# A change to a kernel

A Trainium2 kernel in raw Bass. Each change is traced through the code before it is run; then its result is given, and at the end why.

## The inputs

The reference program's inputs, by name, type and shape:

~~~text
L0_attn_hidden_state: float32 [2, 512, 256]
L0_attn_ln_w: float32 [256]
L0_attn_ln_b: float32 [256]
L0_attn_Wk: float32 [256, 256]
L0_attn_Wv: float32 [256, 256]
L0_attn_Wr: float32 [256, 256]
L0_attn_Wo: float32 [256, 256]
L0_attn_mix_k: float32 [256]
L0_attn_mix_v: float32 [256]
L0_attn_mix_r: float32 [256]
L0_attn_time_decay: float32 [256]
L0_attn_current_token_weight: float32 [256]
L0_ffn_router_w: float32 [256, 16]
L0_ffn_router_b: float32 [16]
L0_ffn_expert_w: float32 [256, 256]
L0_ffn_expert_b: float32 [256]
L1_attn_Wq: float32 [256, 256]
L1_attn_Wk: float32 [256, 256]
L1_attn_Wv: float32 [256, 256]
L1_attn_Wb: float32 [256, 16]
L1_attn_Wo: float32 [256, 256]
L1_attn_conv_q: float32 [4]
L1_attn_conv_k: float32 [4]
L1_attn_conv_v: float32 [4]
L1_attn_onorm_w: float32 [16]
L1_ffn_w12: float32 [8, 256, 256]
L1_ffn_w3: float32 [8, 256, 128]
L1_ffn_router_w: float32 [8, 256]
L1_ffn_expert_bias: float32 [8]
L1_ffn_sw1: float32 [1024, 256]
L1_ffn_sw2: float32 [1024, 256]
L1_ffn_sw3: float32 [256, 1024]
~~~

## The kernel

This version passes the check below. Parts that the changes do not touch are left out, as marked.

~~~python
from contextlib import ExitStack
import concourse.bass as bass
from concourse import mybir
F32 = mybir.dt.float32
F32R = mybir.dt.float32r
U32 = mybir.dt.uint32
ALU = mybir.AluOpType
ACT = mybir.ActivationFunctionType
AX_X = mybir.AxisListType.X
P = 128
B, T, D = 2, 512, 256
N = B * T
NT = N // P
TB = T // P
C = D // P
LN_EPS = 1e-5
class Core:
    def __init__(self, nc, ctx):
        self.nc, self.ctx, self.named = nc, ctx, {}
    def sb(self, name, shape):
        return self.ctx.enter_context(self.nc.sbuf_tensor(name, shape, F32))
# ... lines 22 to 96 left out
        for which in range(2):
# ... lines 98 to 116 left out
        count = [0]
        def link(ins):
            count[0] += 1
            ins.then_inc(order, 1)
            pool.wait_ge(order, count[0])
# ... lines 122 to 152 left out
    def sem(self, name):
        if name not in self.named:
            self.named[name] = self.ctx.enter_context(self.nc.semaphore(name))
        return self.named[name]
def four_tiles(group):
    first, ins_step, out_step = group[0], group[1].offset - group[0].offset, group[2].offset - group[0].offset
    return bass.AP(tensor=first.tensor, offset=first.offset,
                   ap=[list(first.ap[0]), [out_step, 2], [ins_step, 2], [1, P]])
def chain(eng, sem, count):
    def link(ins):
        count[0] += 1
        ins.then_inc(sem, 1)
        eng.wait_ge(sem, count[0])
# ... lines 166 to 169 left out
    def __init__(self, core, name="ln"):
# ... lines 171 to 175 left out
        self.inv = sb(name + "_inverse_std", [P, NT])
# ... lines 177 to 181 left out
    def on_dve(self, dve, link, src, dst, ready=None, order=range(NT), arrived=lambda t: None):
# ... lines 183 to 207 left out
def time_mixing(core, ins):
    nc, sem, norm, x = core.nc, core.sem, core.norm, core.x
    KEY, VALUE, GATE, OUT = range(4)
    with ExitStack() as own:
        def sb(name, shape):
            return own.enter_context(nc.sbuf_tensor(name, shape, F32))
# ... lines 214 to 238 left out
        LN_W, LN_B, MIX_K, MIX_V, MIX_R, DECAY, BONUS = range(7)
# ... lines 240 to 255 left out
        ps = core.ps
# ... lines 257 to 259 left out
        with nc.Block() as block:
            @block.sync
            def _(sp):
# ... lines 263 to 273 left out
            def _(pool):
# ... lines 275 to 288 left out
            def _(pe):
# ... lines 290 to 315 left out
                def project(i, b):
                    pe.wait_ge(w_kept, 1 if i == KEY else 4)
                    if i == KEY:
                        pe.wait_ge(mix_ready, b + 1)
                    pe.wait_ge(xs_ready, C * (b + 1))
                    if i == GATE:
                        pe.wait_ge(k_kept, C * (b + 1))
                    for o in range(C):
                        out = ps[:, bank_of[i] + 2 * b + o, :]
                        for c in range(C):
                            cols = slice(o * P, (o + 1) * P)
                            if i == KEY:
                                last = nc.tensor.matmul(out, w_t[:, i, c, cols], mixed[:, c, b, :], start=c == 0,
                                                        stop=c == C - 1)
                            else:
                                nc.tensor.matmul(out, w_t[:, i, c, cols], xs[:, c, b, 1:], start=c == 0, stop=False)
                                last = nc.tensor.matmul(out, w_prev[:, i - 1, c, cols], xs[:, c, b, :T], start=False,
                                                        stop=c == C - 1)
                        last.then_inc(proj, 1)
# ... lines 335 to 351 left out
            def _(act):
# ... lines 353 to 368 left out
                def keep_rows(b):
                    for c in range(C):
                        act.wait_ge(xl_turned, C * b + c + 1)
                        a(xs[:, c, b, 1:], ps[:, 4 + 2 * b + c, :], ACT.Identity, scale=vec[:, LN_W, c:c + 1],
                          bias=vec[:, LN_B, c:c + 1]).then_inc(xs_ready, 1)
# ... lines 374 to 390 left out
                def keep_projected(i, dst, b, kept):
                    first = 4 if i == KEY else 0
                    for o in range(C):
                        act.wait_ge(proj, C * (B * i + b) + o + 1)
                        nc.scalar.copy(dst[:, o, b, :], ps[:, first + 2 * b + o, :]).then_inc(kept, 1)
                for b in range(B):
                    keep_projected(KEY, k, b, k_kept)
                for b in range(B):
                    act.wait_ge(d_ready, C * (b + 1))
                    a(ea[:, :, b], diff[:, :, b], ACT.Relu).then_inc(clipped, 1)
                    a(eb[:, :, b], diff[:, :, b], ACT.Relu, scale=-1.0).then_inc(clipped, 1)
# ... lines 402 to 406 left out
                    a(ea[:, :, b], ea[:, :, b], ACT.Exp, scale=-1.0).then_inc(cur_prev_exp, 1)
                    a(eb[:, :, b], eb[:, :, b], ACT.Exp, scale=-1.0).then_inc(cur_prev_exp, 1)
# ... lines 409 to 413 left out
                def invert(b):
# ... lines 415 to 417 left out
                    a(ed[:, :, b], ed[:, :, b], ACT.Exp, scale=-1.0).then_inc(den_inverse, 1)
# ... lines 419 to 427 left out
            def _(dve):
# ... lines 429 to 441 left out
                def second_variance(b):
                    own = half_of[b]
                    variance = norm.mv[:, own, 1]
                    link(V.tensor_tensor(variance, variance, norm.inv[:, own], ALU.mult))
                    V.tensor_tensor(variance, variance, norm.inv[:, own], ALU.mult).then_inc(var_half, 1)
                def both_norms(b):
                    own = half_of[b]
# ... lines 449 to 483 left out
                def weights(b):
# ... lines 485 to 490 left out
                    for c in range(C):
                        V.scalar_tensor_tensor(diff[:, c, b], k[:, c, b], vec[:, BONUS, c:c + 1], top[:, c, b, :T],
                                               ALU.add, ALU.subtract).then_inc(d_ready, 1)
                    dve.wait_ge(w_turned, 4)
                    V.tensor_tensor(ed[:, :, b], k[:, :, b], top[:, :, b, 1:], ALU.subtract).then_inc(scaled_ready, 1)
                    for c in range(C):
                        V.scalar_tensor_tensor(ec[:, c, b], top[:, c, b, :T], decay[:, c:c + 1], top[:, c, b, 1:],
                                               ALU.add, ALU.subtract).then_inc(scaled_ready, 1)
# ... lines 499 to 509 left out
                def ratio(b):
                    dve.wait_ge(cur_prev_exp, 2 * b + 2)
                    link(V.tensor_tensor(ed[:, :, b], ea[:, :, b], den[:, :, b, :T], ALU.mult))
                    V.tensor_tensor(ed[:, :, b], ed[:, :, b], eb[:, :, b], ALU.add).then_inc(den_ready, 1)
# ... lines 514 to 549 left out
class AttentionPlaces:
    def __init__(self, nc):
        self.outer, self.stage = ExitStack(), ExitStack()
        def place(stack, name, shape, dt=F32):
            return stack.enter_context(nc.sbuf_tensor(name, shape, dt))
        heads, chunks, strands, chunk = 8, 16, 4, 32
        self.qkv_rows = place(self.outer, "qkv", [P, chunks, 3, P])
# ... lines 557 to 559 left out
        self.beta_t = place(self.outer, "beta_t", [P, P])
        self.n_t = place(self.outer, "n_t", [P, chunks, heads, chunk])
        self.w_r = place(self.stage, "w_r", [P, 2, C, 3 * D + 16], F32R)
def expert_choice(core, ins, places):
    nc, sem, norm, x, ps = core.nc, core.sem, core.norm, core.x, core.ps
    E = 16
# ... lines 566 to 574 left out
    with ExitStack() as own:
        def sb(name, shape):
            return own.enter_context(nc.sbuf_tensor(name, shape, F32))
# ... lines 578 to 594 left out
        with nc.Block() as block:
            @block.sync
            def _(sp):
                core.prefetch_late(sp)
            @block.tensor
            def _(pe):
# ... lines 601 to 636 left out
            def _(act):
                act.wait_ge(core.w_in, core.w_in_total)
                for to, source in projections(0):
                    nc.scalar.copy(to, source).then_inc(w_hi_kept, 1)
                norm.on_act(act, core.ln_eps[:])
                for b in range(B):
                    for c in range(C):
                        act.wait_ge(xf_turned, 2 * b + c + 1)
                        nc.scalar.copy(xf_t[:, c, b * T:(b + 1) * T], ps[:, 2 * b + c, :]).then_inc(xf_kept, 1)
# ... lines 646 to 653 left out
            def _(dve):
# ... lines 655 to 660 left out
                for n in range(NT):
                    t = (n + 4) % NT
                    dve.wait_ge(z_done, n + 1)
                    V.tensor_tensor(both[:, t, :], ps[:, t, 0:W], core.b_ec[:], ALU.add).then_inc(z_kept, 1)
# ... lines 665 to 693 left out
def delta_attention(core, ins, places):
    nc, sem, norm, x, ps, ident = core.nc, core.sem, core.norm, core.x, core.ps, core.ident
    H, DK, CH = 16, 16, 32
    HH = H // C
    G = B * C
    NCH = T // CH
    GROUP = P // CH
    GROUPS = NCH // GROUP
# ... lines 702 to 706 left out
    def place(stack):
        return lambda name, shape, dt=F32: stack.enter_context(nc.sbuf_tensor(name, shape, dt))
    def features(ap):
        return ap.rearrange("p h d -> p (h d)")
    with outer:
        qkv_rows, k_t, qk_t, n_t = places.qkv_rows, places.k_t, places.qk_t, places.n_t
        beta, beta_t = places.beta, places.beta_t
        qkv = qkv_rows[:].rearrange("p n a (h d) -> p n a h d", h=HH)
        q_t = qkv_rows[:, :, 0].rearrange("p n (q i) -> p n q i", q=G)
        PROJ, HI, LO = 3 * D + 2 * HH, 0, 1
        PRODUCTS = ((HI, HI), (HI, LO), (LO, HI))
        ROW_TILES = 2
        HALF_ROWS = P // ROW_TILES
        H4 = HH // ROW_TILES
        xa_ready, x_turned, x_hi, x_lo = sem("xa_ready"), sem("xa_turned"), sem("xa_high"), sem("xa_low")
        proj_done, rows_on_act, rows_on_dve = sem("proj_done"), sem("proj_rows_on_act"), sem("proj_rows_on_dve")
        conv_done, silu_done = sem("conv_done"), sem("silu_done")
        beta_on_pe, beta_done = sem("beta_on_pe"), sem("beta_done")
        ss_ready, ss_root = sem("ss_ready"), sem("ss_root")
        kq_ready, kq_turned, kq_kept = sem("kq_ready"), sem("kq_turned"), sem("kq_kept")
        KEYS, QUERIES = 1, 2
        def of(g, which):
            return 2 * g + which
        spread_act, spread_dve, spread_pool = sem("keys_on_act"), sem("keys_on_dve"), sem("keys_on_pool")
# ... lines 731 to 734 left out
        def gram(left, spread, g, banks):
            for n in range(g * GROUP, (g + 1) * GROUP):
                for q in range(G):
                    for r in range(ROW_TILES):
                        rows = slice(r * HALF_ROWS, (r + 1) * HALF_ROWS)
                        at = n % GROUP * P
                        last = nc.tensor.matmul(ps[strand[q], banks[r], at:at + P], left[rows, n, q, :],
                                                spread[rows, :, n % GROUP, q, :], start=True, stop=True,
                                                skip_group_check=True)
            return last
        with stage:
            sb = place(stage)
            x_r = sb("x_r", [P, 2, C, N], F32R)
            x_places = x_r[:].rearrange("p h c (b t i) -> p h c b t i", b=B, t=TB)
            w_r = places.w_r
            SLOTS = 6
            rows_in = sb("proj_rows", [P, SLOTS, 3 * D])
            logits_in = sb("beta_rows", [P, B, C, TB, HH])
            kbd = sb("keys_by_head", [P, 2, H4, GROUP, G, CH])
            ss = sb("ss", [P, NCH, 2 * HH])
# ... lines 755 to 761 stand in the diff
            DVE_HEADS, ACT_HEADS, POOL_HEADS = (0, 1), (2,), (3,)
            def spread_keys(eng, scale, heads, g):
                eng.wait_ge(kq_kept, of(g, KEYS))
                if g >= 2:
                    eng.wait_ge(gram_done, g - 1)
                keys = k_t[:, g * GROUP:(g + 1) * GROUP].rearrange("p n q i -> p (n q i)")
                for h in heads:
                    last = scale(kbd[:, g % 2, h].rearrange("p n q i -> p (n q i)"), keys, core.own_fourth[:, h:h + 1])
                return last
            with nc.Block() as block:
                @block.gpsimd
                def _(pool):
                    def scale(out, keys, own):
                        return nc.gpsimd.tensor_scalar(out, keys, own, 0.0, ALU.mult, ALU.add)
                    for g in range(GROUPS):
                        spread_keys(pool, scale, POOL_HEADS, g).then_inc(spread_pool, 1)
                @block.tensor
# ... lines 779 to 798 stand in the diff
                        passes = [(ci, *parts) for ci in range(C) for parts in PRODUCTS]
                        for i, (ci, wp, xp) in enumerate(passes):
                            own = x_r[:, xp, ci, b * T + j * P:b * T + (j + 1) * P]
                            for bank, cols in ((QK_BANK, slice(0, 2 * D)), (V_BANK, slice(2 * D, PROJ))):
                                last = nc.tensor.matmul(ps[:, bank, 0:cols.stop - cols.start], own,
                                                        w_r[:, wp, ci, cols], start=i == 0,
                                                        stop=i == len(passes) - 1)
                        last.then_inc(proj_done, 1)
                    def convolve(n):
                        j, m = n // GROUP, n % GROUP
                        bank = ROW_BANKS[n % 2]
                        pe.wait_ge(rows_on_act, B * (j + 1))
# ... lines 811 to 818 stand in the diff
                                b, c = q // C, q % C
                                cols = slice(which * D + c * P, which * D + (c + 1) * P)
                                last = nc.tensor.matmul(ps[strand[q], bank, out],
                                                        core.conv[:, 1 + which, m * CH:(m + 1) * CH],
                                                        rows_in[:, (B * j + b) % SLOTS, cols], start=True,
                                                        stop=m > 0 or j == 0, skip_group_check=True)
                            if m == 0 and j:
                                for q in range(G):
                                    b, c = q // C, q % C
                                    cols = slice(which * D + c * P, which * D + (c + 1) * P)
                                    last = nc.tensor.matmul(ps[q * CH:q * CH + TAPS - 1, bank, out],
                                                            core.conv[:, 1 + which, P:P + TAPS - 1],
                                                            rows_in[:, (B * (j - 1) + b) % SLOTS, cols], start=False,
                                                            stop=True, skip_group_check=True)
                        last.then_inc(conv_done, 1)
                    def select_beta():
                        for m in range(GROUP):
                            for q in range(G):
                                last = nc.tensor.matmul(ps[strand[q], BETA_BANK, m * CH:(m + 1) * CH],
                                                        core.conv[:, 0, m * CH:(m + 1) * CH],
# ... lines 839 to 853 stand in the diff
                        if g == 1:
                            pe.wait_ge(gram_kept, 1)
                        if g == 2:
                            pe.wait_ge(silu_done, NCH)
# ... lines 858 to 887 stand in the diff
                        if k >= SLOTS:
                            act.wait_ge(conv_done, GROUP * (k // B - 2) + 1)
                        nc.scalar.copy(rows_in[:, k % SLOTS, 0:2 * D], ps[:, QK_BANK, :]).then_inc(rows_on_act, 1)
                    def keep_keys(g):
                        act.wait_ge(kq_turned, of(g, KEYS))
                        nc.scalar.copy(k_t[:, g * GROUP:(g + 1) * GROUP].rearrange("p n q i -> p (n q i)"),
                                       ps[:, K_BANK, :]).then_inc(kq_kept, 1)
                    def keep_queries(g):
                        act.wait_ge(kq_turned, of(g, QUERIES))
                        nc.scalar.copy(qkv_rows[:, g * GROUP:(g + 1) * GROUP, 0],
                                       ps[:, Q_BANK, :].rearrange("p (n f) -> p n f", n=GROUP)).then_inc(kq_kept, 1)
                    def keep_gram(g):
                        act.wait_ge(gram_done, g + 1)
                        to, rows = gram_rows(n_t, g, GRAM_BANKS[g])
# ... lines 902 to 911 stand in the diff
                        g = n // GROUP
# ... lines 913 to 920 stand in the diff
                            keep_keys(n // GROUP - 1)
                            spread_keys(act, scale, ACT_HEADS, n // GROUP - 1).then_inc(spread_act, 1)
                        if n in (7, 11):
# ... lines 924 to 941 stand in the diff
                    V = nc.vector
                    link = chain(dve, sem("dve_order"), core.dve_count)
                    for t in range(NT):
                        last = norm.tile_stats(x, t)
                    link(last)
                    norm.gather_stats().then_inc(norm.var_ready, 1)
                    norm.inverse_std(dve, link)
                    def normalize(j):
                        for t in (j, TB + j):
                            V.tensor_scalar(xa[:, t, :], x[:, t, :], norm.mv[:, t, 0:1], norm.inv[:, t:t + 1],
# ... lines 952 to 958 stand in the diff
                    keep_low(0)
                    normalize(TB - 1)
                    for j in range(1, TB):
                        keep_low(j)
                    def keep_rows(k):
                        dve.wait_ge(proj_done, k + 1)
                        if k >= SLOTS:
                            dve.wait_ge(conv_done, GROUP * (k // B - 2) + 1)
                        V.tensor_copy(rows_in[:, k % SLOTS, 2 * D:], ps[:, V_BANK, 0:D])
                        V.tensor_copy(logits_in[:, k % B, :, k // B], ps[:, V_BANK, D:D + 2 * HH]
# ... lines 969 to 1004 stand in the diff
        MAPS = NCH * HH
        HPAIRS = HH * DK // CH
        PAIRS = NCH // 2
        WARM_AGAIN = 24
        heads = [slice(a * CH, (a + 1) * CH) for a in range(HPAIRS)]
        sb = place(outer)
        area = sb("area", [P, 16 * 1024])
        spread_r = area[:, 0:MAPS * HALF_ROWS].rearrange("p (m g r) -> p m g r", m=MAPS, g=2)
        nm = area[:, 8192:12288].rearrange("p (j q i) -> p j q i", j=CH, q=G)
        inv = area[:, 12288:16384].rearrange("p (r q c) -> p r q c", r=CH, q=G)
        key_value = n_t[:].rearrange("p n h i -> p (n h i)").rearrange("p (n h a d) -> p n h a d", n=NCH, h=HH, a=2)
        terms = core.after_proj[:, 0:8 * P]
        y_part = core.after_proj[:, 8 * P:16 * P].rearrange("p (k n a f) -> p k n a f", k=2, n=2, a=HG)
        wu = area[:, 8192:12288].rearrange("p (a n f) -> p a n f", a=2, n=NCH)
        w_t = k_t
        STATES, U_SLOTS, U_KEPT = 8, 8, 4
        states = area[:, 12288:16384].rearrange("p (k q f) -> p k q f", k=STATES, q=G)
        u = core.after_proj[:, 0:U_KEPT * P].rearrange("p (k f) -> p k f", k=U_KEPT)
        u_place = area[:, 0:U_SLOTS * 4 * P].rearrange("p (k h q e) -> p k h q e", k=U_SLOTS, h=HH, q=G)
# ... lines 1024 to 1026 left out
        ms = sb("ms", [P, GROUPS, G * HH])
        shift = sb("y_shift", [P, NT])
        WS_BANK, O_BANKS, OUT_BANKS = 4, (5, 6), (7, 0, 1, 2)
        after = core.norm_after
        tiles_of = [[b * TB + g for b in range(B)] for g in range(GROUPS)]
        Y_BANKS, T_BANKS, W_BANKS = ((0, 1), (2, 3)), (4, 5), (6, 7)
# ... lines 1033 to 1039 stand in the diff
        spread_on_act, spread_on_dve = sem("inverse_spread_on_act"), sem("inverse_spread_on_dve")
        wu_done, wu_turned, w_turned = sem("wu_done"), sem("wu_turned"), sem("delta_w_turned")
        y_on = {0: sem("wu_kept_on_act"), 1: sem("wu_kept_on_dve")}
        parts_on = {0: sem("wu_parts_on_dve"), 1: sem("wu_parts_on_act")}
        w_on = {0: sem("delta_w_on_act"), 1: sem("delta_w_on_dve")}
        ws_done, u_ready, ku_done, state_ready = (
            [sem(f"{name}_{b}") for b in range(B)] for name in ("ws_done", "u_ready", "ku_done", "state_ready"))
# ... lines 1047 to 1051 left out
        rows_of = [slice(b * 64, (b + 1) * 64) for b in range(B)]
# ... lines 1053 to 1061 left out
        def y_rows(p):
            first = Y_BANKS[p % 2][0]
# ... lines 1064 to 1072 left out
        with nc.Block() as block:
            @block.tensor
            def _(pe):
# ... lines 1076 to 1085 left out
                for k in range(QUADS - 1):
# ... lines 1087 to 1089 left out
                    if k == Q_GRAM_BANKS[0]:
                        pe.wait_ge(qk_kept, GROUPS)
                    turn_rows(k, k, range(k * ROWS, (k + 1) * ROWS))
                    if k < GROUPS:
# ... lines 1094 to 1096 left out
                        gram(k_t, queries, k, Q_GRAM_BANKS).then_inc(qk_done, 1)
# ... lines 1098 to 1104 left out
                def inverted(p):
                    if p >= 2:
                        kept(pe, y_on, p - 2)
                    for n in (2 * p, 2 * p + 1):
                        for a in range(HG):
                            at = (n % 2 * HG + a) * HALF_ROWS
                            for h in range(H4):
                                for r in range(ROW_TILES):
                                    rows = slice(r * HALF_ROWS, (r + 1) * HALF_ROWS)
# ... lines 1114 to 1119 left out
                def turn_parts(p):
# ... lines 1121 to 1123 left out
                    for i in range(2):
                        for a in range(HG):
                            at = (i * HG + a) * P
# ... lines 1127 to 1168 left out
                def by_attention(g, h):
                    pe.wait_ge(u_spread, G * (g + 1) * GROUP)
                    pe.wait_ge(qk_masked, (g + 1) * GROUP // 2)
# ... lines 1172 to 1179 left out
                def turn(g):
                    pe.wait_ge(on_ready, g + 1)
                    for q in range(G):
                        last = nc.tensor.transpose(ps[:, OUT_BANKS[g], q * P:(q + 1) * P],
                                                   o[:, g % 2, q * P:(q + 1) * P], ident[:])
                    last.then_inc(o_turned, 1)
                def project(g, parts=range(B * C)):
                    pe.wait_ge(ot_kept, g + 1)
                    pe.wait_ge(wo_scaled, 1)
                    for q in parts:
                        b, c = q // C, q % C
                        last = nc.tensor.matmul(ps[:, OUT_BANKS[g], b * D:(b + 1) * D], o_t[:, g % 2, q * P:(q + 1) * P],
                                                core.w_o[:, c, :], start=c == 0, stop=c == C - 1)
                    if q == B * C - 1:
                        last.then_inc(wo_done, 1)
                kept(pe, w_on, PAIRS - 2)
                kept(pe, w_on, PAIRS - 1)
                for n in range(NCH):
# ... lines 1198 to 1209 left out
                    if n == 11:
                        turn(0)
                    if n >= 12:
                        project(0, (n - 12,))
                for q in range(G):
                    by_query(3, q)
                for h in range(HH):
                    by_attention(3, h)
                turn(1)
                turn(2)
                project(1)
                turn(3)
                project(2)
                project(3)
# ... lines 1224 to 1229 stand in the diff
                    act.wait_ge(r_turned, k + 1)
                    rows = ps[:, bank, 0:count * P].rearrange("p (r m) -> p r m", m=MAPS)
                    for side in range(2):
                        last = a(spread_rows(r, count, side), rows, ACT.Copy, scale=core.own_side[:, side:side + 1])
                    last.then_inc(spread_on_act, 1)
                def spread_queries(g):
                    if g:
                        act.wait_ge(qk_done, g)
                    for h in range(H4):
                        last = a(queries[:, h], q_t[:, g * GROUP:(g + 1) * GROUP], ACT.Copy,
                                 scale=core.own_fourth[:, h:h + 1])
                    last.then_inc(queries_spread, 1)
                def keep_qk(g):
                    act.wait_ge(qk_done, g + 1)
                    to, rows = gram_rows(qk_t, g, Q_GRAM_BANKS)
                    nc.scalar.copy(to, rows).then_inc(qk_kept, 1)
# ... lines 1246 to 1251 left out
                def keep_inverted(p):
# ... lines 1253 to 1255 left out
                    to, rows = y_rows(p)
                    nc.scalar.copy(to, rows).then_inc(y_on[0], 1)
                def keep_parts(p):
                    act.wait_ge(wu_turned, p + 1)
                    to, rows = parts_rows(p)
                    nc.scalar.copy(to, rows).then_inc(parts_on[1], 1)
                def keep_w(p):
                    act.wait_ge(w_turned, p + 1)
                    to, rows = w_rows(p)
                    nc.scalar.copy(to, rows).then_inc(w_on[0], 1)
# ... lines 1266 to 1272 left out
                def spread_u(n):
                    if n == 0:
                        act.wait_ge(zeroed, 2)
# ... lines 1276 to 1288 left out
                def root(g):
                    act.wait_ge(ms_ready, g + 1)
                    a(ms[:, g], ms[:, g], ACT.Sqrt, scale=1.0 / DK, bias=core.ln_eps[:]).then_inc(ms_root, 1)
                def keep_turned(g):
# ... lines 1293 to 1295 left out
                    nc.scalar.copy(o_t[:, g % 2], ps[:, OUT_BANKS[g], :]).then_inc(ot_kept, 1)
# ... lines 1297 to 1300 left out
                def normalize_y(g):
                    act.wait_ge(y_inverse, g + 1)
                    for b, t in enumerate(tiles_of[g]):
                        a(y[:, t], ps[:, OUT_BANKS[g], b * D:(b + 1) * D], ACT.Identity, bias=shift[:, t:t + 1],
                          scale=norm.inv[:, t:t + 1]).then_inc(y_normed, 1)
# ... lines 1306 to 1329 left out
            def _(pool):
                g_ = nc.gpsimd
                g_.memset(inv, 0.0).then_inc(zeroed, 1)
                pool.wait_ge(n_turned, QUADS)
                g_.tensor_copy(key_value[:, :, :, 1], qkv[:, :, V_ - 1]).then_inc(pairs_ready, 1)
# ... lines 1335 to 1341 left out
                pool.wait_ge(qk_kept, GROUPS)
                for n in range(0, NCH, 2):
                    g_.tensor_tensor(qk_t[:, n:n + 2], qk_t[:, n:n + 2],
                                     core.upto[:].unsqueeze(1).unsqueeze(1).to_broadcast([P, 2, HH, CH]),
                                     ALU.mult).then_inc(qk_masked, 1)
                pool.wait_ge(wu_done, PAIRS)
                g_.memset(u_place, 0.0).then_inc(zeroed, 1)
            @block.vector
            def _(dve):
                V = nc.vector
                link = chain(dve, sem("dve_order"), core.dve_count)
                by_token = beta_t[:].rearrange("p (q i) -> p q i", q=G)
                for k in range(QUADS):
                    dve.wait_ge(n_turned, k + 1)
                    below = slice(k * ROWS, CH)
                    src = ps[:, k, :].rearrange("p (j q i) -> p j q i", j=ROWS, q=G)
# ... lines 1358 to 1368 stand in the diff
                    part = terms[:, 0:below * G * (j + 1)].rearrange("p (i q c) -> p i q c", q=G, c=j + 1)
                    rows = nm[:, j].rearrange("p q i -> p i q")[:, j + 1:]
                    link(V.tensor_tensor(part, rows.unsqueeze(3).to_broadcast([P, below, G, j + 1]),
                                         inv[:, j, :, 0:j + 1].unsqueeze(1).to_broadcast([P, below, G, j + 1]),
                                         ALU.mult))
                    last = V.tensor_tensor(inv[:, j + 1:, :, 0:j + 1], inv[:, j + 1:, :, 0:j + 1], part, ALU.subtract)
# ... lines 1375 to 1381 left out
                rows = ps[:, QUADS - 3, 0:2 * P].rearrange("p (r m) -> p r m", m=MAPS)
                for side in range(2):
                    last = V.tensor_scalar(spread_rows(CH - 2, 2, side), rows, core.own_side[:, side:side + 1], None,
                                           ALU.mult)
                last.then_inc(spread_on_dve, 1)
                def keep_inverted(p):
# ... lines 1388 to 1390 left out
                    to, rows = y_rows(p)
                    V.tensor_copy(to, rows).then_inc(y_on[1], 1)
                def keep_parts(p):
                    dve.wait_ge(wu_turned, p + 1)
                    to, rows = parts_rows(p)
                    V.tensor_copy(to, rows).then_inc(parts_on[0], 1)
                def keep_w(p):
                    dve.wait_ge(w_turned, p + 1)
                    to, rows = w_rows(p)
                    V.tensor_copy(to, rows).then_inc(w_on[1], 1)
# ... lines 1401 to 1407 left out
                def keep_u(b, n):
                    dve.wait_ge(ws_done[b], n + 1)
                    if n >= U_KEPT:
                        dve.wait_ge(u_spread, G * (n - U_KEPT + 1))
                    V.tensor_tensor(u[rows_of[b], n % U_KEPT], wu[rows_of[b], 1, n], ps[rows_of[b], WS_BANK, 0:P],
                                    ALU.subtract).then_inc(u_ready[b], 1)
                def keep_state(b, n):
# ... lines 1415 to 1417 left out
                    own = slice(b * C, (b + 1) * C)
                    V.tensor_tensor(state_before(n + 1)[:, own].rearrange("p q (a f) -> p q a f", a=HPAIRS),
                                    ps[:, own, 0:CH].unsqueeze(2).to_broadcast([P, C, HPAIRS, CH]),
                                    core.same_head[:].rearrange("p (a f) -> p a f", a=HPAIRS).unsqueeze(1)
                                    .to_broadcast([P, C, HPAIRS, CH]), ALU.mult).then_inc(state_ready[b], 1)
                def sums(g):
                    dve.wait_ge(squared, g + 1)
                    V.tensor_reduce(ms[:, g], osq[:, g % 2].rearrange("p (h e) -> p h e", e=DK), AX_X, ALU.add) \
                        .then_inc(ms_ready, 1)
                def scale_rows(g):
                    dve.wait_ge(ms_root, g + 1)
                    link(V.reciprocal(ms[:, g], ms[:, g]))
                    if g >= 2:
                        dve.wait_ge(o_turned, g - 1)
                    V.tensor_tensor(o[:, g % 2].rearrange("p (h e) -> p h e", e=DK),
                                    ps[:, O_BANKS[g % 2], :].rearrange("p (h e) -> p h e", e=DK),
                                    ms[:, g].unsqueeze(2).to_broadcast([P, G * HH, DK]), ALU.mult) \
                        .then_inc(on_ready, 1)
# ... lines 1436 to 1443 left out
                def inverse_y(g):
                    dve.wait_ge(y_std, g + 1)
                    link(V.reciprocal(by_group(norm.inv)[:, :, g], by_group(norm.std)[:, :, g]))
                    V.scalar_tensor_tensor(by_group(shift)[:, :, g], by_group(norm.mv)[:, :, g, 0], -1.0,
                                           by_group(norm.inv)[:, :, g], ALU.mult, ALU.mult).then_inc(y_inverse, 1)
# ... lines 1449 to 1486 left out
def expert_mixture(core, ins, out):
    nc, sem, norm, x, ps, ident = core.nc, core.sem, core.norm, core.x, core.ps, core.ident
    E = 8
    SH = core.SH
    HI, LO = 0, 1
    PRODUCTS = ((HI, HI), (HI, LO), (LO, HI))
    HID = SH + E
    with ExitStack() as own:
        def sb(name, shape, dt=F32):
            return own.enter_context(nc.sbuf_tensor(name, shape, dt))
# ... lines 1497 to 1507 left out
        first = sb("first", [P, NT, E])
# ... lines 1509 to 1518 left out
        after, after_inverse, xm_on_act = core.norm_after, sem("ln_after_inverse"), sem("xm_on_act")
# ... lines 1520 to 1542 left out
        FIRST, PER_STEP = 4, 2
# ... lines 1544 to 1557 left out
        def groups_of(step):
            first = FIRST + step * PER_STEP
            return range(first, first + PER_STEP) if step < TURN_STEPS else ()
        with nc.Block() as block:
            @block.tensor
            def _(pe):
# ... lines 1564 to 1568 left out
                for b in range(B):
                    pe.wait_ge(xm_ready, (b + 1) * TB // 2)
                    pe.wait_ge(xm_on_act, (b + 1) * TB // 2)
# ... lines 1572 to 1589 left out
                def up(n):
                    b, a = n // HID, n % HID
                    bank = 4 + 2 * (n % 2)
# ... lines 1593 to 1602 left out
                def down(n):
# ... lines 1604 to 1608 left out
                    if a == 0 and b:
                        pe.wait_ge(y_ready, b * TB)
# ... lines 1611 to 1628 left out
            def _(act):
                a = nc.scalar.activation
                def high_weights(n):
                    nc.scalar.copy(four(groups[n][1][HI]), four_tiles(groups[n][0])).then_inc(kept_act, 1)
                a(after.std[:], after.mv[:, :, 1], ACT.Sqrt, bias=core.ln_eps[:]).then_inc(after.std_ready, 1)
# ... lines 1634 to 1640 left out
                nc.scalar.copy(router_t[:].rearrange("p c e -> p (c e)"), ps[:, 3, 0:C * E]).then_inc(router_kept, 1)
                for n in range(B * C):
                    act.wait_ge(xm_turned, n + 1)
                    own = (n % C, slice((n // C) * T, (n // C + 1) * T))
                    nc.scalar.copy(xm_r[:, HI, own[0], own[1]], ps[:, n, :]).then_inc(xm_hi_kept, 1)
                for n in range(B * C):
                    own = (n % C, slice((n // C) * T, (n // C + 1) * T))
                    act.wait_ge(xm_lo_kept, n + 1)
                    nc.scalar.copy(xm_t[:, own[0], own[1]], ps[:, n, :]).then_inc(xm_kept, 1)
# ... lines 1650 to 1654 left out
                def high(n):
# ... lines 1656 to 1662 left out
                    nc.scalar.copy(hidden_r[:, n % 2, HI, :], hidden[:, n % 4, :]).then_inc(hidden_hi, 1)
# ... lines 1664 to 1676 left out
            def _(sp):
# ... lines 1678 to 1680 left out
                for part in range(2):
                    sp.wait_ge(kept_dve, quad_kept[2 * part + 1])
                    for e in range(4 * part, 4 * part + 4):
                        sp.dma_start(share[:, e, :], core.share_dram[e].partition_broadcast(P)) \
                            .then_inc(share_in[part], 16)
# ... lines 1686 to 1691 left out
            def _(pool):
                for n in range(STEPS - 1):
# ... lines 1694 to 1703 left out
                    nc.gpsimd.tensor_tensor(hidden_r[:, n % 2, LO, :], hidden[:, n % 4, :],
                                            hidden_r[:, n % 2, HI, :], ALU.subtract).then_inc(hidden_lo, 1)
            @block.vector
            def _(dve):
# ... lines 1708 to 1722 left out
                for n in range(B * C):
                    own = (n % C, slice((n // C) * T, (n // C + 1) * T))
# ... lines 1725 to 1799 left out
        core = Core(nc, ctx)
        core.x = core.sb("x", [P, NT, D])
        core.ident = core.sb("ident", [P, P])
        core.ones = core.sb("ones", [P, P])
        core.ln_eps = core.sb("ln_eps", [P, 1])
        core.l2_eps = core.sb("l2_eps", [P, 1])
        core.ps = ctx.enter_context(nc.psum_tensor("ps", [P, 8, 512], F32))
        core.norm = Norm(core)
        core.norm_after = Norm(core, "ln_after")
        core.dve_count = [0]
# ... lines 1810 to 1838 left out
~~~

## The check

Each version is built for the chip and then run in the instruction-level simulator with its race detector on. The run must end, and the outputs must be finite and agree with the reference within bounds. A version can fail by a data race, a semaphore race, a deadlock, NaN or inf, wrong values, a read of memory that it has not written, or a refusal by the build. The simulator fills memory that was never written with NaN and refuses most reads of bytes that still belong to an earlier tile.

## Change 1, to the kernel above

~~~diff
--- before.py
+++ after.py
@@ -755,7 +755,7 @@
             xa = qk_t[:].rearrange("p n h i -> p (n h i)")[:, 0:NT * D].rearrange("p (t d) -> p t d", t=NT)
             sq = qk_t[:].rearrange("p n h i -> p (n h i)")[:, NT * D:].rearrange("p (s n f) -> p s n f", s=2, n=GROUP)
             ROW_BANKS, QK_BANK, V_BANK, K_BANK, Q_BANK = (0, 1), 2, 3, 4, 5
-            BETA_BANK = QK_BANK
+            BETA_BANK, X_BANK = QK_BANK, 4
             GRAM_BANKS = ((6, 7), (6, 7), (0, 1), (6, 7))
             TURN_AT = {6: 0, 10: 1, 14: 2}
             GRAM_AT = {8: 0, 12: 1}
@@ -779,20 +779,18 @@
                 def _(pe):
                     for n in range(WARM_UP):
                         nc.tensor.transpose(ps[:, 0, 0:P], ident[:], ident[:])
-                    for j in range(TB):
+                    def turn_x(j):
                         pe.wait_ge(xa_ready, B * (j + 1))
                         for c in range(C):
                             for b in range(B):
                                 at = (c * B + b) * P
-                                last = nc.tensor.transpose(ps[:, j, at:at + P], xa[:, b * TB + j, c * P:(c + 1) * P],
-                                                           ident[:])
+                                last = nc.tensor.transpose(ps[:, X_BANK + j, at:at + P],
+                                                           xa[:, b * TB + j, c * P:(c + 1) * P], ident[:])
                         last.then_inc(x_turned, 1)
                     def project(k):
                         j, b = k // B, k % B
                         pe.wait_ge(x_hi, j + 1)
                         pe.wait_ge(x_lo, j + 1)
-                        if k < 2:
-                            pe.wait_ge(x_lo, TB)
                         if k:
                             pe.wait_ge(rows_on_act, k)
                             pe.wait_ge(rows_on_dve, k)
@@ -811,8 +809,6 @@
                         pe.wait_ge(rows_on_dve, B * (j + 1))
                         if n >= 2:
                             pe.wait_ge(silu_done, n - 1)
-                        else:
-                            pe.wait_ge(x_lo, TB)
                         for which in range(3):
                             out = slice(which * P, (which + 1) * P)
                             for q in range(G):
@@ -839,15 +835,20 @@
                                                         logits_in[:, q // C, q % C].rearrange("p j h -> p (j h)"),
                                                         start=True, stop=True, skip_group_check=True)
                         last.then_inc(beta_on_pe, 1)
-                    def turn(g):
-                        for part, bank, which in ((KEYS, K_BANK, 1), (QUERIES, Q_BANK, 0)):
-                            pe.wait_ge(kq_ready, of(g, part))
-                            if g:
-                                pe.wait_ge(kq_kept, of(g - 1, part))
-                            for i in range(GROUP):
-                                last = nc.tensor.transpose(ps[:, bank, i * P:(i + 1) * P],
-                                                           features(qkv[:, g * GROUP + i, which]), ident[:])
-                            last.then_inc(kq_turned, 1)
+                    def turn(g, part):
+                        bank, which = ((K_BANK, 1), (Q_BANK, 0))[part - KEYS]
+                        pe.wait_ge(kq_ready, of(g, part))
+                        if g:
+                            pe.wait_ge(kq_kept, of(g - 1, part))
+                        else:
+                            pe.wait_ge(x_lo, TB)
+                        for i in range(GROUP):
+                            last = nc.tensor.transpose(ps[:, bank, i * P:(i + 1) * P],
+                                                       features(qkv[:, g * GROUP + i, which]), ident[:])
+                        last.then_inc(kq_turned, 1)
+                    def stay_warm(count):
+                        for _ in range(count):
+                            nc.tensor.transpose(ps[:, V_BANK, 0:P], ident[:], ident[:])
                     def inside_chunks(g):
                         for spread in (spread_act, spread_dve, spread_pool):
                             pe.wait_ge(spread, g + 1)
@@ -858,30 +859,39 @@
                         if g == 3:
                             pe.wait_ge(gram_kept, 2)
                         gram(k_t, kbd[:, g % 2], g, GRAM_BANKS[g]).then_inc(gram_done, 1)
+                    turn_x(0)
+                    turn_x(1)
                     project(0)
+                    turn_x(2)
+                    turn_x(3)
                     project(1)
                     for n in range(NCH):
                         convolve(n)
-                        if n % 2 and (n + 3) // 2 < NT:
-                            project((n + 3) // 2)
+                        if n % 2 == 0 and n // 2 + 2 < NT:
+                            project(n // 2 + 2)
                         if n in GRAM_AT:
                             inside_chunks(GRAM_AT[n])
                         if n in TURN_AT:
-                            turn(TURN_AT[n])
+                            turn(TURN_AT[n], KEYS)
+                            turn(TURN_AT[n], QUERIES)
                     select_beta()
                     inside_chunks(2)
-                    turn(3)
+                    stay_warm(16)
+                    turn(3, KEYS)
                     pe.wait_ge(beta_done, 1)
                     nc.tensor.transpose(ps[:, BETA_BANK, P:2 * P], beta[:].rearrange("p n h -> p (n h)"), ident[:]) \
                         .then_inc(beta_on_pe, 1)
+                    stay_warm(12)
                     inside_chunks(3)
+                    turn(3, QUERIES)
+                    stay_warm(8)
                 @block.scalar
                 def _(act):
                     a = nc.scalar.activation
                     norm.on_act(act, core.ln_eps[:])
                     for j in range(TB):
                         act.wait_ge(x_turned, j + 1)
-                        nc.scalar.copy(x_places[:, HI, :, :, j], ps[:, j, :].rearrange("p (c b i) -> p c b i", c=C, b=B)) \
+                        nc.scalar.copy(x_places[:, HI, :, :, j], ps[:, X_BANK + j, :].rearrange("p (c b i) -> p c b i", c=C, b=B)) \
                             .then_inc(x_hi, 1)
                     def keep_rows(k):
                         act.wait_ge(proj_done, k + 1)
@@ -902,10 +912,10 @@
                         nc.scalar.copy(to, rows).then_inc(gram_kept, 1)
                     def scale(out, keys, own):
                         return a(out, keys, ACT.Copy, scale=own)
-                    def roots(g):
+                    def roots(g, heads=slice(0, 2 * HH), count=None):
                         own = slice(g * GROUP, (g + 1) * GROUP)
-                        act.wait_ge(ss_ready, g + 1)
-                        a(ss[:, own], ss[:, own], ACT.Sqrt, bias=core.l2_eps[:]).then_inc(ss_root, 1)
+                        act.wait_ge(ss_ready, count or g + 1)
+                        a(ss[:, own, heads], ss[:, own, heads], ACT.Sqrt, bias=core.l2_eps[:]).then_inc(ss_root, 1)
                     keep_rows(0)
                     keep_rows(1)
                     for n in range(NCH):
@@ -913,8 +923,8 @@
                         act.wait_ge(conv_done, n + 1)
                         a(qkv_rows[:, n].rearrange("p a f -> p (a f)"), ps[:, ROW_BANKS[n % 2], 0:3 * P], ACT.Silu) \
                             .then_inc(silu_done, 1)
-                        if n % 2 and (n + 3) // 2 < NT:
-                            keep_rows((n + 3) // 2)
+                        if n % 2 == 0 and n // 2 + 2 < NT:
+                            keep_rows(n // 2 + 2)
                         if n in (3, 7, 11):
                             roots(g)
                         if n in (6, 10, 14):
@@ -924,18 +934,19 @@
                             keep_queries(n // GROUP - 1)
                         if n in (9, 13):
                             keep_gram(n // GROUP - 2)
-                    roots(3)
+                    roots(3, slice(HH, 2 * HH), GROUPS)
+                    keep_gram(2)
                     keep_queries(2)
+                    keep_keys(3)
+                    spread_keys(act, scale, ACT_HEADS, 3).then_inc(spread_act, 1)
+                    roots(3, slice(0, HH), GROUPS + 1)
                     act.wait_ge(beta_on_pe, 1)
                     a(beta[:].rearrange("p (j m) h -> p m j h", m=GROUP),
                       ps[:, BETA_BANK, 0:P].rearrange("p (m j h) -> p m j h", m=GROUP, j=TB), ACT.Sigmoid) \
                         .then_inc(beta_done, 1)
-                    keep_gram(2)
-                    keep_keys(3)
-                    spread_keys(act, scale, ACT_HEADS, 3).then_inc(spread_act, 1)
+                    keep_gram(3)
                     act.wait_ge(beta_on_pe, 2)
                     nc.scalar.copy(beta_t[:], ps[:, BETA_BANK, P:2 * P])
-                    keep_gram(3)
                     keep_queries(3)
                 @block.vector
                 def _(dve):
@@ -952,7 +963,7 @@
                                             ALU.subtract, ALU.mult).then_inc(xa_ready, 1)
                     def keep_low(j):
                         dve.wait_ge(x_hi, j + 1)
-                        V.tensor_tensor(x_places[:, LO, :, :, j], ps[:, j, :].rearrange("p (c b i) -> p c b i", c=C, b=B),
+                        V.tensor_tensor(x_places[:, LO, :, :, j], ps[:, X_BANK + j, :].rearrange("p (c b i) -> p c b i", c=C, b=B),
                                         x_places[:, HI, :, :, j], ALU.subtract).then_inc(x_lo, 1)
                     for j in range(TB - 1):
                         normalize(j)
@@ -969,36 +980,50 @@
                                       .rearrange("p (c h) -> p c h", c=C)).then_inc(rows_on_dve, 1)
                     def scale(out, keys, own):
                         return V.tensor_scalar(out, keys, own, None, ALU.mult)
-                    def squares(g):
-                        rows = qkv_rows[:, g * GROUP:(g + 1) * GROUP, 0:2].rearrange("p n a f -> p n (a f)")
-                        return V.tensor_tensor(sq[:, g % 2], rows, rows, ALU.mult)
-                    def sums(g):
-                        V.tensor_reduce(ss[:, g * GROUP:(g + 1) * GROUP],
-                                        sq[:, g % 2].rearrange("p n (a d) -> p n a d", d=DK), AX_X,
-                                        ALU.add).then_inc(ss_ready, 1)
-                    def scale_rows(g):
+                    def squares(g, parts=slice(0, 2)):
+                        rows = qkv_rows[:, g * GROUP:(g + 1) * GROUP, parts].rearrange("p n a f -> p n (a f)")
+                        return V.tensor_tensor(sq[:, g % 2, :, parts.start * P:parts.stop * P], rows, rows, ALU.mult)
+                    def sums(g, parts=slice(0, 2)):
+                        V.tensor_reduce(ss[:, g * GROUP:(g + 1) * GROUP, parts.start * HH:parts.stop * HH],
+                                        sq[:, g % 2, :, parts.start * P:parts.stop * P]
+                                        .rearrange("p n (a d) -> p n a d", d=DK), AX_X, ALU.add).then_inc(ss_ready, 1)
+                    def inverse_norms(g, parts, count):
+                        norms = ss[:, g * GROUP:(g + 1) * GROUP, parts.start * HH:parts.stop * HH]
+                        dve.wait_ge(ss_root, count)
+                        link(V.reciprocal(norms, norms))
+                        if parts.start == 0:
+                            own = ss[:, g * GROUP:(g + 1) * GROUP, 0:HH]
+                            link(V.tensor_scalar(own, own, float(DK) ** -0.5, None, ALU.mult))
+                    def scale_rows(g, which):
                         own = slice(g * GROUP, (g + 1) * GROUP)
-                        dve.wait_ge(ss_root, g + 1)
-                        link(V.reciprocal(ss[:, own], ss[:, own]))
-                        link(V.tensor_scalar(ss[:, own, 0:HH], ss[:, own, 0:HH], float(DK) ** -0.5, None, ALU.mult))
-                        for which in (1, 0):
-                            rows = qkv_rows[:, own, which].rearrange("p n (h d) -> p n h d", d=DK)
-                            V.tensor_tensor(rows, rows, ss[:, own, which * HH:(which + 1) * HH].unsqueeze(3)
-                                            .to_broadcast([P, GROUP, HH, DK]), ALU.mult).then_inc(kq_ready, 1)
+                        rows = qkv_rows[:, own, which].rearrange("p n (h d) -> p n h d", d=DK)
+                        V.tensor_tensor(rows, rows, ss[:, own, which * HH:(which + 1) * HH].unsqueeze(3)
+                                        .to_broadcast([P, GROUP, HH, DK]), ALU.mult).then_inc(kq_ready, 1)
                     keep_rows(0)
                     keep_rows(1)
-                    for g in range(GROUPS):
-                        if g < GROUPS - 1:
-                            keep_rows(2 * g + 2)
+                    for g in range(GROUPS - 1):
+                        keep_rows(2 * g + 2)
+                        keep_rows(2 * g + 3)
+                        if g:
+                            spread_keys(dve, scale, DVE_HEADS, g - 1).then_inc(spread_dve, 1)
                         dve.wait_ge(silu_done, (g + 1) * GROUP)
                         link(squares(g))
-                        if g < GROUPS - 1:
-                            keep_rows(2 * g + 3)
                         sums(g)
-                        scale_rows(g)
-                        if g < GROUPS - 1:
-                            spread_keys(dve, scale, DVE_HEADS, g).then_inc(spread_dve, 1)
-                    spread_keys(dve, scale, DVE_HEADS, GROUPS - 1).then_inc(spread_dve, 1)
+                        inverse_norms(g, slice(0, 2), g + 1)
+                        scale_rows(g, 1)
+                        scale_rows(g, 0)
+                    last, keys, queries = GROUPS - 1, slice(1, 2), slice(0, 1)
+                    spread_keys(dve, scale, DVE_HEADS, last - 1).then_inc(spread_dve, 1)
+                    dve.wait_ge(silu_done, NCH)
+                    link(squares(last, keys))
+                    sums(last, keys)
+                    link(squares(last, queries))
+                    inverse_norms(last, keys, GROUPS)
+                    scale_rows(last, 1)
+                    sums(last, queries)
+                    spread_keys(dve, scale, DVE_HEADS, last).then_inc(spread_dve, 1)
+                    inverse_norms(last, queries, GROUPS + 1)
+                    scale_rows(last, 0)
         ROWS = 4
         QUADS = CH // ROWS
         HG = 2
@@ -1033,7 +1058,7 @@
         Q_GRAM_BANKS = (6, 7)
         queries = core.after_proj[:, 8 * P:24 * P].rearrange("p (h n q i) -> p h n q i", h=H4, n=GROUP, q=G)
         queries_spread, qk_done, qk_kept = sem("queries_spread"), sem("qk_done"), sem("qk_kept")
-        qk_masked = sem("qk_masked")
+        qk_masked, diagonal_set = sem("qk_masked"), sem("diagonal_set")
         n_turned, pairs_ready = sem("n_turned"), sem("pairs_ready")
         nm_kept, zeroed, inv_done, r_turned = (sem("nm_kept"), sem("zeroed"), sem("inv_done"),
                                                    sem("inverse_turned"))
@@ -1224,6 +1249,11 @@
             @block.scalar
             def _(act):
                 a = nc.scalar.activation
+                act.wait_ge(zeroed, 1)
+                first = inv[:, 0]
+                diagonal = bass.AP(tensor=first.tensor, offset=first.offset,
+                                   ap=[list(first.ap[0]), [CH, G], [P + 1, CH]])
+                nc.scalar.copy(diagonal, beta_t[:].rearrange("p (q i) -> p q i", q=G)).then_inc(diagonal_set, 1)
                 act.wait_ge(n_turned, QUADS)
                 nc.scalar.copy(key_value[:, :, :, 0], qkv[:, :, K_ - 1]).then_inc(pairs_ready, 1)
                 def spread(k, bank, r, count):
@@ -1358,11 +1388,7 @@
                     V.tensor_tensor(nm[:, k * ROWS:(k + 1) * ROWS, :, below], src[:, :, :, below],
                                     by_token[:, :, below].unsqueeze(1).to_broadcast([P, ROWS, G, CH - k * ROWS]),
                                     ALU.mult).then_inc(nm_kept, 1)
-                dve.wait_ge(zeroed, 1)
-                first = inv[:, 0]
-                diagonal = bass.AP(tensor=first.tensor, offset=first.offset,
-                                   ap=[list(first.ap[0]), [CH, G], [P + 1, CH]])
-                link(V.tensor_copy(diagonal, by_token))
+                dve.wait_ge(diagonal_set, 1)
                 dve.wait_ge(nm_kept, QUADS)
                 for j in range(CH - 1):
                     below = CH - 1 - j
~~~

### Trace

1. The hunks in order.
 - Constants: `X_BANK = 4`.
 - PE head: `turn_x(j)` writes banks 4..7 instead of 0..3, and `project` loses `x_lo >= TB` for k < 2.
 - `convolve`: the same wait is removed for n < 2 (banks 0, 1).
 - `turn(g, part)`: split in two, with `x_lo >= TB` when g is 0. `stay_warm` writes bank 3, columns 0:128.
 - PE schedule: `turn_x` and `project` interleaved, later `project` calls on even n, new tail order.
 - ACT: `x_hi` reads banks 4..7, `roots` takes heads and a count, `keep_rows` moves to even n, new tail order.
 - DVE: `keep_low` bank, `squares`/`sums`/`inverse_norms`/`scale_rows` split by part, new order. Touches `sq`, `ss`, `ss_ready`, `ss_root`, `kq_ready`.
 - New semaphore `diagonal_set`; the copy of `beta_t` onto the diagonal of `inv` moves from DVE to ACT.

2. Head of the block: can `project(0)` block the x transposes for ever? PE does `turn_x(0)` (`xa_ready` 2) and `turn_x(1)` (4), then `project(0)` waits `x_hi` 1 and `x_lo` 1. DVE runs normalize 0, 1, 2 and then `keep_low(0)`, which needs `x_hi` 1. ACT gives that after `x_turned` 1. So `x_lo` reaches 1, and `normalize(TB - 1)` brings `xa_ready` to 8. PE then does `turn_x(2)`, `turn_x(3)`. `project(1)` waits `rows_on_act` 1 and `rows_on_dve` 1. ACT reaches `keep_rows(0)` only after four `x_hi` copies, and DVE only after `keep_low(3)`; both need `x_turned` 4, which PE issued before `project(1)`. No cycle.

3. Are the removed `x_lo >= TB` waits still needed? Banks 0..3 no longer hold x. `project` writes banks 2 and 3 and `convolve` writes 0 and 1, where only PE's own warm-up transposes wrote in this block. Banks 4..7 are reused first by `turn(0, KEYS)` at n = 6 (bank 4), then bank 5, then the gram at n = 8 (6, 7). `turn(0, KEYS)` carries `pe.wait_ge(x_lo, TB)`. Each `keep_low(j)` waits `x_hi` j+1, so `x_lo` 4 covers the ACT reads too. Operands: `project(k)` still waits `x_hi` and `x_lo` at j+1. Closed.

4. `project` on even n: k = 2, 3, 4, 5, 6, 7 at n = 0, 2, 4, 6, 8, 10. `convolve(4)` needs four kept rows (projects 2, 3 issued at n = 0, 2), `convolve(8)` six (4, 5 at n = 4, 6), `convolve(12)` eight (6, 7 at n = 8, 10). ACT calls `keep_rows(n // 2 + 2)` on the same n. Slot reuse: k = 6 takes slot 0 and waits `conv_done >= 4*(3-2)+1 = 5`, which means `convolve(4)`, the last reader of slots 0 and 1. k = 7 waits the same 5 for slot 1. Both engines keep this wait, and `convolve(4)` precedes `project(6)`. Closed.

5. Do the three engines cycle in the main loop?
 - g = 0: DVE `keep_rows(2)` and `(3)` need `proj_done` 3 and 4, issued after `convolve(0)` and `convolve(2)`; the latter needs `silu_done` 1. DVE then waits `silu_done` 4; ACT stops in `roots(0)` only after that silu, and `sums(0)` frees it.
 - n = 6: `project(5)` needs `rows_on_dve` 5. DVE `keep_rows(4)` follows `scale_rows(0, 0)`, which needs only `ss_root` 1. Then `turn(0, ...)` needs `kq_ready` 1 and 2, already given. ACT `keep_keys(0)` makes `kq_kept` 1, which frees DVE `spread_keys(..., 0)` placed after `keep_rows(5)`. ACT is past `keep_rows(5)` once PE issues `project(5)`, before the turn.
 - n = 8: `inside_chunks(0)` wants the DVE spread 1, placed before the g = 1 wait for `silu_done` 8. `convolve(7)` does not depend on that gram.
 - n = 10: `project(7)` needs `rows_on_dve` 7, from `keep_rows(6)` in g = 2, after `ss_root` 2; ACT issued `roots(1)` at n = 7. `turn(1)` needs `kq_ready` 3, 4 and `kq_kept` 1, 2, with `keep_queries(0)` at n = 7.
 - n = 12 and 14: DVE spread 2 precedes `silu_done` 12. `turn(2)` needs `kq_kept` 3 and 4, given by n = 11.
 No cycle.

6. Tail counts. ACT makes `kq_kept` 5 at n = 14, 6 in `keep_queries(2)`, 7 in `keep_keys(3)`, 8 last, so `of(g, which)` still holds. `kq_turned` runs 7 (KEYS), 8 (QUERIES); `kq_ready` 7 from `scale_rows(last, 1)`, 8 from `scale_rows(last, 0)`. `ss_ready` and `ss_root` reach 3 in the loop, 4 for keys, 5 for queries; `roots` and `inverse_norms` use 4 and 5.

7. Tail progress.
 - DVE spreads g = 2 on `kq_kept` 5, so `inside_chunks(2)` runs after `silu_done` 16 (banks 0, 1 free of the silu reads), and ACT `keep_gram(2)` passes.
 - DVE's key path needs only `ss_root` 4, issued before `keep_gram(2)`. `turn(3, KEYS)` follows, then `keep_keys(3)`.
 - DVE issued `sums(last, queries)` before its last spread, so ACT's second root is fed. Sigmoid has `beta_on_pe` 1, and PE gets `beta_done`.
 - `inside_chunks(3)` needs spreads 4, all released by `kq_kept` 7, and `gram_kept` 2.
 - PE waits for none of `keep_gram(3)`, the `beta_t` copy and `keep_queries(3)`. `turn(3, QUERIES)` needs `ss_root` 5 and `kq_kept` 6, neither of which depends on it.
 Progress is complete.

8. Does `stay_warm` strike a bank being read? It writes bank 3. The last DVE read of it is `keep_rows(7)`, and `convolve(12)` waited `rows_on_dve` 8; both DVE copies precede that increment on a strict FIFO engine. No accumulation group is open in bank 3. Beta uses bank 2, which ACT last read in `keep_rows(7)` (`rows_on_act` 8), and the second beta write waits `beta_done`. No collision: the Trainium skill's PSUM page bars two engines on one bank and quadrant at once, and every pair here is separated by a semaphore.

9. Split shapes. Keys: rows `[:, 12:16, 1:2]` become [128, 4, 128]; `sq[:, 1, :, 128:256]` matches, since `sq` holds 2048 = 2*4*256 elements. `sums` gives [128, 4, 8] into `ss[:, 12:16, 8:16]`; queries go to columns 0:8. `link(squares(last, queries))` writes the other half of `sq` from the one `sums(keys)` reads. `sums(queries)` is after that link. `inverse_norms(keys)` skips the DK factor as `parts.start` is 1; queries get it, as does slice(0, 2) on columns 0:HH. The skill's Vector page warns that DRAIN does not make a same-engine read after write safe; each reciprocal and scale is in `link`, so the next reader waits.

10. Are keys scaled in place under a reader? `scale_rows(last, 1)` touches part 1, and `squares(last, keys)` was linked. Query rows are squared (linked) before `scale_rows(last, 0)`. `keep_queries(3)` overwrites them only after `kq_turned` 8.

11. The diagonal on ACT. The first element is `inv[:, 0]`, with steps [32, 4] and [129, 32]: element (q, i) sits at i*128 + q*32 + i, which is row i, column i of q. The last offset is 31*128 + 96 + 31 = 4095, inside the 4096. The input [128, 4, 32] matches, fp32 in SBUF, legal for ScalarE. ACT waits `zeroed` 1, Pool's first increment; the second sits behind `wu_done`, so it cannot meet that wait first. DVE waits `diagonal_set` before touching `inv`, and the Pool zeros are ordered through ACT's wait. `beta_t` was written in the preceding Block, and the DVE product `nm` reads it across the same boundary. Pool's memset is its first instruction, so ACT's wait ends.

12. Names: `heads`, `last`, `keys`, `queries` are local to their functions. SBUF does not grow. One semaphore is added; the total cannot be formed from the printed lines.

13. Weighing: no fault was found. The riskiest new access is the key transpose into bank 4 over x, closed by `pe.wait_ge(x_lo, TB)` in `turn`. Next is ACT's write into `inv`, closed by `zeroed` and `diagonal_set`. The forecast is a pass, with residual risk in left-out lines that touch the same tiles.

Verdict before the run: it passes the check (chance of passing: 90 in 100).

### Result

The version passed the check. It also gave the right result on a Trainium2 chip.

## Why change 1 passed

A near version deadlocked:

~~~text
DeadlockException: Deadlock detected!
simulate(): machine quiescent with 31 timeline(s) still parked — deadlock:
  core 0 I-1126: parked on SemWait { wait: SyncWait { sync_type: semaphore, id: 174, ant_name: Some("kq_kept"), wait_mode: sem_ge_imm, wait_value: Some(1), wait_reg: None }, receive_overhead_ns: 35 }
  core 0 I-1191: parked on SemWait { wait: SyncWait { sync_type: semaphore, id: 164, ant_name: Some("proj_rows_on_act"), wait_mode: sem_ge_imm, wait_value: Some(1), wait_reg: None }, receive_overhead_ns: 12 }
[cut]
~~~

From that version to this one:

~~~diff
--- before.py
+++ after.py
@@ -864,6 +864,6 @@
                     project(0)
                     turn_x(2)
+                    turn_x(3)
                     project(1)
-                    turn_x(3)
                     for n in range(NCH):
                         convolve(n)
~~~

The easiest place to break was the PE head. `project(1)` waits `pe.wait_ge(rows_on_act, k)` with k = 1. ACT makes that first increment in `keep_rows(0)`, which stands after its loop over all four `act.wait_ge(x_turned, j + 1)`. So `x_turned` must be able to reach 4 before PE stops at `project(1)`. The printed order `turn_x(2)`, `turn_x(3)`, `project(1)` ensures it. `project(0)` may stand earlier because it skips the row waits and needs only `x_hi` and `x_lo` at 1, which the first transposes supply.

In the near version `turn_x(3)` follows `project(1)`. PE holds at `proj_rows_on_act` 1, ACT needs `x_turned` 4, and the transposes that would give it are queued behind PE's wait. The message names that wait in I-1191, likely PE's. I-1126, waiting on `kq_kept` 1, is likely Pool's first `spread_keys`, a victim downstream. DVE is held too: `keep_low(3)` needs `x_hi` 4.

The rule comes from the code and is confirmed by the message: an in-order stream cannot pass a wait whose increment depends on work placed after it. Moving x to banks 4 to 7 is covered separately by `pe.wait_ge(x_lo, TB)` in `turn`.

The trace in hindsight. The forecast was right. Step 2 decided it: it found that ACT's and DVE's first kept rows "need `x_turned` 4, which PE issued before `project(1)`", exactly the order that the near version breaks. The recount agrees on `conv_done` 5 for k = 6 and 7, `kq_kept` up to 8, `ss_root` 4 and 5, and the last diagonal offset 4095. Step 13 ranked the reuse of bank 4 as riskiest, while the near run shows the head order to be as fragile. Step 12 could not total the semaphores from the printed lines; the pass settles that the build accepts them, and leaves no doubt about progress through the rewritten tail.

To carry over. When a change interleaves producer calls with consumer calls on one in-order engine, follow each wait to the engine that signals it and check whether that engine first runs a whole loop needing every producer call, including those placed after the wait.
